# Second layernorm's normalisation moved from the scalar to the vector engine, and the shared expert's selector product removed from the expert loop

A Trainium2 kernel in raw Bass, reviewed for correctness before it was run.

## The reference

~~~python
import numpy as np
import jax
import jax.numpy as jnp
def _softmax(x, axis=-1):
    return jax.nn.softmax(x, axis=axis)
def _gelu(x):
    return jax.nn.gelu(x, approximate=True)
def _silu(x):
    return jax.nn.silu(x)
def _sigmoid(x):
    return jax.nn.sigmoid(x)
def _layernorm(x, axis=-1, eps=1e-05):
    m = jnp.mean(x, axis=axis, keepdims=True)
    v = jnp.var(x, axis=axis, keepdims=True)
    return (x - m) / jnp.sqrt(v + eps)
def _scatter_add(tgt, idx, src, axis=0):
    return tgt.at[idx].add(src)
def _segment_sum(src, seg, n):
    return jax.ops.segment_sum(src, seg, n)
kernel_name = 'mk_adaln_d1_jaxref_r8_4c14a4'
def setup_inputs(seed: int=0):
    np.random.seed(seed)
    _w = jnp.asarray
    def _L0_attn_setup():
        import jax, jax.numpy as jnp
        import numpy as np
        B, S, D = (2, 256, 128)
        H, DH = (16, 64)
        DQL, DKVL = (64, 64)
        DR = 64
        TOPK = 64
        LN_EPS = 1e-05
        ROPE_BASE = 10000.0
        def _rope_tables(seq_len, dim):
            inv_freq = 1.0 / ROPE_BASE ** (np.arange(0, dim, 2, dtype=np.float32) / dim)
            t = np.arange(seq_len, dtype=np.float32)
            freqs = np.outer(t, inv_freq)
            cos = np.concatenate([np.cos(freqs), np.cos(freqs)], -1)[:, ::2]
            sin = np.concatenate([np.sin(freqs), np.sin(freqs)], -1)[:, ::2]
            return (jnp.asarray(cos), jnp.asarray(sin))
        def _apply_rope_subspace(x, d_rope):
            s = x.shape[-2]
            cos, sin = _rope_tables(s, d_rope)
            xr, xp = (x[..., :d_rope], x[..., d_rope:])
            e, o = (xr[..., 0::2], xr[..., 1::2])
            rot = jnp.stack([e * cos - o * sin, e * sin + o * cos], axis=-1).reshape(xr.shape)
            return jnp.concatenate([rot, xp], axis=-1)
        def _reference_tuple_inner(x, w_down_q, w_down_kv, w_up_q, w_up_k, w_up_v, w_out, ln_scale, ln_bias):
            b, s, d = x.shape
            residual = x
            mu = jnp.mean(x, axis=-1, keepdims=True)
            var = jnp.mean((x - mu) ** 2, axis=-1, keepdims=True)
            h = (x - mu) * jax.lax.rsqrt(var + LN_EPS) * ln_scale + ln_bias
            c_q = h @ w_down_q.T
            c_kv = h @ w_down_kv.T
            q = (c_q @ w_up_q.T).reshape(b, s, H, DH).transpose(0, 2, 1, 3)
            k = (c_kv @ w_up_k.T).reshape(b, s, H, DH).transpose(0, 2, 1, 3)
            v = (c_kv @ w_up_v.T).reshape(b, s, H, DH).transpose(0, 2, 1, 3)
            q = _apply_rope_subspace(q, DR)
            k = _apply_rope_subspace(k, DR)
            scale = 1.0 / np.sqrt(DH).astype(np.float32)
            scores = jnp.einsum('bhqd,bhkd->bhqk', q, k) * scale
            _, indices = jax.lax.top_k(scores, min(TOPK, s))
            attn = jax.nn.softmax(scores, axis=-1)
            out = jnp.einsum('bhqk,bhkd->bhqd', attn, v)
            out = out.transpose(0, 2, 1, 3).reshape(b, s, H * DH)
            out = out @ w_out.T + residual
            return (out, indices.astype(jnp.int64))
        key = jax.random.key(seed)
        ks = jax.random.split(key, 7)
        init = lambda k, shape: jax.random.normal(k, shape, jnp.float32) * 0.02
        return {'x': jax.random.normal(ks[0], (B, S, D), jnp.float32), 'w_down_q': init(ks[1], (DQL, D)), 'w_down_kv': init(ks[2], (DKVL, D)), 'w_up_q': init(ks[3], (H * DH, DQL)), 'w_up_k': init(ks[4], (H * DH, DKVL)), 'w_up_v': init(ks[5], (H * DH, DKVL)), 'w_out': init(ks[6], (D, H * DH)), 'ln_scale': jnp.ones((D,), jnp.float32), 'ln_bias': jnp.zeros((D,), jnp.float32)}
    _L0_attn_in = _L0_attn_setup()
    def _L0_ffn_setup():
        import jax, jax.numpy as jnp
        import numpy as np
        from jax import lax
        HIDDEN = 128
        INTER = 64
        E = 64
        K = 6
        G = 8
        TG = 4
        NSH = 2
        ISH = INTER * NSH
        def _moe_forward(hidden_states, gate_w, gate_bias, eg_w, eu_w, ed_w, sg_w, su_w, sd_w):
            B, S, H = hidden_states.shape
            x = hidden_states.reshape(-1, H)
            T = x.shape[0]
            shared = jax.nn.silu(x @ sg_w.T) * (x @ su_w.T) @ sd_w.T
            logits = x @ gate_w.T
            scores = jax.nn.sigmoid(logits) + gate_bias
            group_scores = scores.reshape(T, G, E // G).max(axis=-1)
            _, sel_groups = lax.top_k(group_scores, TG)
            group_mask = jnp.zeros((T, G), scores.dtype).at[jnp.arange(T)[:, None], sel_groups].set(1.0)
            mask = jnp.repeat(group_mask, E // G, axis=1)
            masked_scores = scores * mask
            topk_w, topk_i = lax.top_k(masked_scores, K)
            topk_w = topk_w / (topk_w.sum(axis=-1, keepdims=True) + 1e-08)
            comb = jnp.zeros((T, E), x.dtype).at[jnp.arange(T)[:, None], topk_i].add(topk_w)
            h = jax.nn.silu(jnp.einsum('th,eih->eti', x, eg_w)) * jnp.einsum('th,eih->eti', x, eu_w)
            routed = jnp.einsum('eti,ehi,te->th', h, ed_w, comb)
            return (shared + routed).reshape(B, S, H)
        key = jax.random.key(seed)
        ks = jax.random.split(key, 9)
        s = 0.02
        return {'hidden_states': jax.random.normal(ks[0], (1, 128, HIDDEN), jnp.float32), 'gate_w': jax.random.normal(ks[1], (E, HIDDEN), jnp.float32) * s, 'gate_bias': jnp.zeros((E,), jnp.float32), 'eg_w': jax.random.normal(ks[2], (E, INTER, HIDDEN), jnp.float32) * s, 'eu_w': jax.random.normal(ks[3], (E, INTER, HIDDEN), jnp.float32) * s, 'ed_w': jax.random.normal(ks[4], (E, HIDDEN, INTER), jnp.float32) * s, 'sg_w': jax.random.normal(ks[5], (ISH, HIDDEN), jnp.float32) * s, 'su_w': jax.random.normal(ks[6], (ISH, HIDDEN), jnp.float32) * s, 'sd_w': jax.random.normal(ks[7], (HIDDEN, ISH), jnp.float32) * s}
    _L0_ffn_in = _L0_ffn_setup()
    _L0_c = _w((lambda *s: np.random.randn(*s).astype(np.float32) * 0.05)(8, 128))
    _L0_wmod = _w((lambda *s: np.random.randn(*s).astype(np.float32) * 0.05)(128, 6 * 128) * 128 ** (-0.5))
    _d = {'L0_attn_x': _L0_attn_in['x'], 'L0_attn_w_down_q': _L0_attn_in['w_down_q'], 'L0_attn_w_down_kv': _L0_attn_in['w_down_kv'], 'L0_attn_w_up_q': _L0_attn_in['w_up_q'], 'L0_attn_w_up_k': _L0_attn_in['w_up_k'], 'L0_attn_w_up_v': _L0_attn_in['w_up_v'], 'L0_attn_w_out': _L0_attn_in['w_out'], 'L0_attn_ln_scale': _L0_attn_in['ln_scale'], 'L0_attn_ln_bias': _L0_attn_in['ln_bias'], 'L0_ffn_gate_w': _L0_ffn_in['gate_w'], 'L0_ffn_gate_bias': _L0_ffn_in['gate_bias'], 'L0_ffn_eg_w': _L0_ffn_in['eg_w'], 'L0_ffn_eu_w': _L0_ffn_in['eu_w'], 'L0_ffn_ed_w': _L0_ffn_in['ed_w'], 'L0_ffn_sg_w': _L0_ffn_in['sg_w'], 'L0_ffn_su_w': _L0_ffn_in['su_w'], 'L0_ffn_sd_w': _L0_ffn_in['sd_w'], 'L0_c': _L0_c, 'L0_wmod': _L0_wmod}
    _x0 = _d['L0_attn_x']
    _d['L0_attn_x'] = jax.random.normal(jax.random.fold_in(jax.random.key(seed), 1), (8, 256, 128), dtype=_x0.dtype)
    del _x0
    return _d
def reference(L0_attn_x, L0_attn_w_down_q, L0_attn_w_down_kv, L0_attn_w_up_q, L0_attn_w_up_k, L0_attn_w_up_v, L0_attn_w_out, L0_attn_ln_scale, L0_attn_ln_bias, L0_ffn_gate_w, L0_ffn_gate_bias, L0_ffn_eg_w, L0_ffn_eu_w, L0_ffn_ed_w, L0_ffn_sg_w, L0_ffn_su_w, L0_ffn_sd_w, L0_c, L0_wmod):
    def _L0_attn_ref(x, w_down_q, w_down_kv, w_up_q, w_up_k, w_up_v, w_out, ln_scale, ln_bias):
        import jax, jax.numpy as jnp
        import numpy as np
        B, S, D = (2, 256, 128)
        H, DH = (16, 64)
        DQL, DKVL = (64, 64)
        DR = 64
        TOPK = 64
        LN_EPS = 1e-05
        ROPE_BASE = 10000.0
        def _rope_tables(seq_len, dim):
            inv_freq = 1.0 / ROPE_BASE ** (np.arange(0, dim, 2, dtype=np.float32) / dim)
            t = np.arange(seq_len, dtype=np.float32)
            freqs = np.outer(t, inv_freq)
            cos = np.concatenate([np.cos(freqs), np.cos(freqs)], -1)[:, ::2]
            sin = np.concatenate([np.sin(freqs), np.sin(freqs)], -1)[:, ::2]
            return (jnp.asarray(cos), jnp.asarray(sin))
        def _apply_rope_subspace(x, d_rope):
            s = x.shape[-2]
            cos, sin = _rope_tables(s, d_rope)
            xr, xp = (x[..., :d_rope], x[..., d_rope:])
            e, o = (xr[..., 0::2], xr[..., 1::2])
            rot = jnp.stack([e * cos - o * sin, e * sin + o * cos], axis=-1).reshape(xr.shape)
            return jnp.concatenate([rot, xp], axis=-1)
        def _reference_tuple_inner(x, w_down_q, w_down_kv, w_up_q, w_up_k, w_up_v, w_out, ln_scale, ln_bias):
            b, s, d = x.shape
            residual = x
            mu = jnp.mean(x, axis=-1, keepdims=True)
            var = jnp.mean((x - mu) ** 2, axis=-1, keepdims=True)
            h = (x - mu) * jax.lax.rsqrt(var + LN_EPS) * ln_scale + ln_bias
            c_q = h @ w_down_q.T
            c_kv = h @ w_down_kv.T
            q = (c_q @ w_up_q.T).reshape(b, s, H, DH).transpose(0, 2, 1, 3)
            k = (c_kv @ w_up_k.T).reshape(b, s, H, DH).transpose(0, 2, 1, 3)
            v = (c_kv @ w_up_v.T).reshape(b, s, H, DH).transpose(0, 2, 1, 3)
            q = _apply_rope_subspace(q, DR)
            k = _apply_rope_subspace(k, DR)
            scale = 1.0 / np.sqrt(DH).astype(np.float32)
            scores = jnp.einsum('bhqd,bhkd->bhqk', q, k) * scale
            _, indices = jax.lax.top_k(scores, min(TOPK, s))
            attn = jax.nn.softmax(scores, axis=-1)
            out = jnp.einsum('bhqk,bhkd->bhqd', attn, v)
            out = out.transpose(0, 2, 1, 3).reshape(b, s, H * DH)
            out = out @ w_out.T + residual
            return (out, indices.astype(jnp.int64))
        return _reference_tuple_inner(x, w_down_q, w_down_kv, w_up_q, w_up_k, w_up_v, w_out, ln_scale, ln_bias)[0]
    def _L0_ffn_ref(hidden_states, gate_w, gate_bias, eg_w, eu_w, ed_w, sg_w, su_w, sd_w):
        import jax, jax.numpy as jnp
        import numpy as np
        from jax import lax
        HIDDEN = 128
        INTER = 64
        E = 64
        K = 6
        G = 8
        TG = 4
        NSH = 2
        ISH = INTER * NSH
        def _moe_forward(hidden_states, gate_w, gate_bias, eg_w, eu_w, ed_w, sg_w, su_w, sd_w):
            B, S, H = hidden_states.shape
            x = hidden_states.reshape(-1, H)
            T = x.shape[0]
            shared = jax.nn.silu(x @ sg_w.T) * (x @ su_w.T) @ sd_w.T
            logits = x @ gate_w.T
            scores = jax.nn.sigmoid(logits) + gate_bias
            group_scores = scores.reshape(T, G, E // G).max(axis=-1)
            _, sel_groups = lax.top_k(group_scores, TG)
            group_mask = jnp.zeros((T, G), scores.dtype).at[jnp.arange(T)[:, None], sel_groups].set(1.0)
            mask = jnp.repeat(group_mask, E // G, axis=1)
            masked_scores = scores * mask
            topk_w, topk_i = lax.top_k(masked_scores, K)
            topk_w = topk_w / (topk_w.sum(axis=-1, keepdims=True) + 1e-08)
            comb = jnp.zeros((T, E), x.dtype).at[jnp.arange(T)[:, None], topk_i].add(topk_w)
            h = jax.nn.silu(jnp.einsum('th,eih->eti', x, eg_w)) * jnp.einsum('th,eih->eti', x, eu_w)
            routed = jnp.einsum('eti,ehi,te->th', h, ed_w, comb)
            return (shared + routed).reshape(B, S, H)
        return _moe_forward(hidden_states, gate_w, gate_bias, eg_w, eu_w, ed_w, sg_w, su_w, sd_w)
    x = L0_attn_x
    mod = (_silu(L0_c) @ L0_wmod).reshape(L0_c.shape[0], 6, 1, -1)
    sa, ca, ga, sb, cb, gb = (mod[:, 0], mod[:, 1], mod[:, 2], mod[:, 3], mod[:, 4], mod[:, 5])
    ga = (2 * (ga >= 0) - 1) * jnp.maximum(jnp.abs(ga), 0.25)
    gb = (2 * (gb >= 0) - 1) * jnp.maximum(jnp.abs(gb), 0.25)
    h = _layernorm(x, axis=-1) * (1 + ca) + sa
    x = x + ga * _L0_attn_ref(h, L0_attn_w_down_q, L0_attn_w_down_kv, L0_attn_w_up_q, L0_attn_w_up_k, L0_attn_w_up_v, L0_attn_w_out, L0_attn_ln_scale, L0_attn_ln_bias)
    h = _layernorm(x, axis=-1) * (1 + cb) + sb
    x = x + gb * _L0_ffn_ref(h, L0_ffn_gate_w, L0_ffn_gate_bias, L0_ffn_eg_w, L0_ffn_eu_w, L0_ffn_ed_w, L0_ffn_sg_w, L0_ffn_su_w, L0_ffn_sd_w)
    return x
_drawn_inputs = setup_inputs
def setup_inputs(seed=0):
    import zlib
    import numpy as np
    out = dict(_drawn_inputs(seed))
    spreads = {'L0_attn_ln_scale': (1.0, 0.6),
     'L0_attn_ln_bias': (0.0, 0.8),
     'L0_ffn_gate_bias': (0.0, 0.8)}
    factors = {'L0_attn_w_down_q': 8.0,
     'L0_attn_w_down_kv': 8.0,
     'L0_attn_w_up_q': 8.0,
     'L0_attn_w_up_k': 8.0,
     'L0_attn_w_up_v': 8.0,
     'L0_attn_w_out': 8.0,
     'L0_ffn_gate_w': 8.0,
     'L0_ffn_eg_w': 8.0,
     'L0_ffn_eu_w': 8.0,
     'L0_ffn_ed_w': 8.0,
     'L0_ffn_sg_w': 8.0,
     'L0_ffn_su_w': 8.0,
     'L0_ffn_sd_w': 8.0}
    for name, (base, spread) in spreads.items():
        noise = np.random.default_rng([zlib.crc32(name.encode()), seed]).standard_normal(out[name].shape)
        drawn = base * np.exp(spread * noise) if base else spread * noise
        out[name] = jnp.asarray(drawn.astype(out[name].dtype))
    for name, factor in factors.items():
        out[name] = (out[name] * factor).astype(out[name].dtype)
    return out
~~~

## The kernel before

This version passed the check below.

Parts that the change does not touch are left out, as marked.

~~~python
from contextlib import ExitStack
from itertools import count
import numpy as np
import concourse.bass as bass
from concourse import mybir
F32 = mybir.dt.float32
F32R = mybir.dt.float32r
ALU = mybir.AluOpType
ACT = mybir.ActivationFunctionType
AX = mybir.AxisListType
ds = bass.ds
P = 128
B, SEQ, D = 8, 256, 128
T = B * SEQ
NT = T // P
CH = 512
NCH = T // CH
H, DH, DL = 16, 64, 64
NP = H // 2
E, INTER, K_EXP = 64, 64, 6
G, K_GRP = 8, 4
NPAIR = 1 + E // 2
WCOL = 512
WVAL = 384
LN_EPS = 1e-5
QK_SCALE = DH ** -0.5
TAKEN = -3e38
FILLER = -2e38
SWAP = [i ^ 1 for i in range(32)]
def bcast(ap, axis, n):
    return ap.unsqueeze(axis).to_broadcast([*ap.shape[:axis], n, *ap.shape[axis:]])
def wait(eng, sem, value):
    if isinstance(value, int) and value <= 0:
        return
    eng.wait_ge(sem, value)
def chunks(eng):
    yield 0
# ... lines 38 to 68 left out
def adaln_kernel(nc, io, out):
    ctx = ExitStack()
    with ctx:
        attn_mem, ahead_mem, moe_mem = ExitStack(), ExitStack(), ExitStack()
        def sb(name, shape, dt=F32, where=ctx):
            return where.enter_context(nc.sbuf_tensor(name, shape, dt))
        def sem(name):
            return ctx.enter_context(nc.semaphore(name))
        x_sb = sb("x_sb", [P, NT, D])
        mod = sb("mod", [P, B, 6, D])
        ident = sb("ident", [P, P])
        gate_w = sb("gate_w", [P, E])
        gate_b = sb("gate_b", [P, E])
        w_raw = [sb(f"w_raw{i}", [P, WCOL]) for i in range(2)]
        w_hi = [sb(f"w_hi{i}", [P, WCOL], F32R) for i in range(2)]
        w_lo = [sb(f"w_lo{i}", [P, WCOL], F32R) for i in range(2)]
        ones = sb("ones", [P, CH], F32R)
        stats = sb("stats", [P, 10, 6])
        mv = sb("mv", [P, 10, 2])
        var_eps = sb("var_eps", [P, 10])
        rstd = sb("rstd", [P, 10])
        unused = sb("unused", [P, P])
        unused_pool = sb("unused_pool", [P, 1])
        shift_b = sb("shift_b", [P, 4])
        minus_half = sb("minus_half", [P, 4])
        h2_hi = sb("h2_hi", [P, T], F32R)
        h2_lo = sb("h2_lo", [P, T], F32R)
        comb_s = sb("comb_s", [P, T], F32R)
        h2_now = sb("h2_now", [P, 2, D])
        h2t_now = sb("h2t_now", [P, SEQ])
        scores_of = [sb(f"scores{i}", [P, 2, E + 8]) for i in range(2)]
        chosen = sb("chosen", [P, 2, E + 8])
        grp = sb("grp", [P, 2, 2 * G])
# ... lines 102 to 156 left out
        ps = ctx.enter_context(nc.psum_tensor("ps", [P, 8, CH], F32))
# ... lines 158 to 166 left out
        acc = [ps[:, 4 + i, :] for i in range(4)]
        def ring(u, c, r):
            return ps[:, (3 * c + r) % 4, :]
        in_names = ("x", "c_t", "w_mod", "w_down", "w_up", "wv_diag", "wo_t", "ln_col", "rope",
                    "ident", "gate_w", "gate_b")
        in_x = [sem(f"in_x{c}") for c in range(NCH)]
        in_s = {n: sem("in_" + n) for n in in_names[1:]}
        in_w = [sem("in_w_even"), sem("in_w_odd")]
        (c_silu, c_spread, mod_mm, mod_copied, mod_one, w_up_split_hi, w_up_split,
         wvo_mm, wvo_ready) = map(sem, (
            "c_silu", "c_spread", "mod_mm", "mod_copied", "mod_one", "w_up_split_hi", "w_up_split",
            "wvo_mm", "wvo_ready"))
        st_a, ag_a, nm_a, ml_a, h0_ready, st_b, ag_b, hn_ready, hT_mm, hT_ready, \
            lat_mm, cq_hi, ckv_hi, ckvt_ready, cq_ready, ckv_ready = map(sem, (
                "st_a", "ag_a", "nm_a", "ml_a", "h0_ready", "st_b", "ag_b", "hn_ready",
                "hT_mm", "hT_ready", "lat_mm", "cq_hi", "ckv_hi", "ckvt_ready", "cq_ready", "ckv_ready"))
        up_mm, scaled_ready, swap_ready, sin_done, qk_ready, s_mm, max_ready, neg_ready, exp_done, \
            inv_ready, probs0_ready, probs0b_ready, probs1_ready, t_mm, t0_copied, t1_copied, kv_ready, pv_mm, mix_ready, fin_mm, \
            fin_copied, gated, x2_ready = map(sem, (
                "up_mm", "scaled_ready", "swap_ready", "sin_done", "qk_ready", "s_mm", "max_ready",
                "neg_ready", "exp_done", "inv_ready", "probs0_ready", "probs0b_ready", "probs1_ready", "t_mm", "t0_copied", "t1_copied",
                "kv_ready", "pv_mm", "mix_ready", "fin_mm", "fin_copied", "gated", "x2_ready"))
        rs_a, rs_b, rs_c = ([sem(f"var_{k}"), sem(f"rstd_{k}")] for k in "abc")
        shift_ready = sem("shift_ready")
        half_ready, sign_ready, size_ready, gate_ready = map(sem, (
            "half_ready", "sign_ready", "size_ready", "gate_ready"))
        st_c, ag_c, nm_c, ml_c, h2_ready, h2t_mm, h2t_ready, h2hi_ready, h2lo_ready = map(sem, (
            "st_c", "ag_c", "nm_c", "ml_c", "h2_ready", "h2t_mm", "h2t_ready", "h2hi_ready",
            "h2lo_ready"))
        filler_ready, logit_mm, exp_ready, plus_ready, sig_ready, sc_ready, gm_ready, gtop, gtop_set, \
            gpick, gmask_ready, masked_ready, etop, etop_set, epick, comb_ready, csum_ready, ceps, \
            cinv, comb2_ready, combt_mm, combt_ready, comb_hi, combs_ready, ones_ready = map(sem, (
                "filler_ready", "logit_mm", "exp_ready", "plus_ready", "sig_ready", "sc_ready",
                "gm_ready", "gtop", "gtop_set", "gpick", "gmask_ready", "masked_ready", "etop",
                "etop_set", "epick", "comb_ready", "csum_ready", "ceps", "cinv", "comb2_ready",
                "combt_mm", "combt_ready", "comb_hi", "combs_ready", "ones_ready"))
        w_rounded, w_split, w_split_down, gate_mm, upx_mm, sel_mm, silu_ready, hu_ready, he_ready, \
            hhi_ready, hlo_ready, down_mm = map(sem, (
                "w_rounded", "w_split", "w_split_down", "gate_mm", "upx_mm", "sel_mm",
                "silu_ready", "hu_ready", "he_ready", "hhi_ready", "hlo_ready", "down_mm"))
        yt_ready, y_mm, y_gated, y_ready, stored = map(sem, (
            "yt_ready", "y_mm", "y_gated", "y_ready", "stored"))
        block = ctx.enter_context(nc.Block())
        @block.sync
        def _(sp):
# ... lines 212 to 222 left out
            for p, par, _ in pairs(sp):
                wait(sp, w_split_down, p - 1)
                sp.dma_start(w_raw[par][:, :], io["w_pairs"][ds(p, 1)].rearrange("o p n -> (o p) n")
                             ).then_inc(in_w[par], 16)
            ov = out.rearrange("(c t p) d -> c p t d", c=NCH, p=P)
            for c in range(NCH):
# ... lines 229 to 232 left out
        def _(pe):
# ... lines 234 to 240 left out
            def other_rows(batches):
                for b in batches:
                    if b >= 6:
                        pe.wait_ge(mod_copied, b + 1)
                    pe.matmul(rows_ps[b], c_rep[:, b, :], w_mod[:, 2 * D:6 * D], start=True,
                              stop=True).then_inc(mod_mm, 1)
            other_rows(range(4))
            pe.wait_ge(in_s["ident"], 16)
# ... lines 249 to 258 left out
            for c in chunks(pe):
                pe.wait_ge(hn_ready, 4 * c + 4)
                for k in range(4):
                    mm = pe.transpose(hT_ps[:, k * P:(k + 1) * P], hn[:, k, :], ident[:, :])
                mm.then_inc(hT_mm, 1)
                if isinstance(c, int) and c == NCH - 1:
                    pe.wait_ge(w_up_split, 4)
# ... lines 266 to 347 left out
            def comb_turn(b, to):
                pe.wait_ge(comb2_ready, b + 1)
                for k in range(2):
                    mm = pe.transpose(to[:, k * P:(k + 1) * P], comb_of[last(b)][:, k, :], ident[:, :])
                mm.then_inc(combt_mm, 1)
            score(0, 0, 0)
            pe.wait_ge(in_s["gate_w"], 16)
            for n, b, j in steps(pe):
# ... lines 356 to 368 left out
                for stage, by in ((score, 1), (mix, -1), (finish, -2), (project, 3), (turn, 0)):
# ... lines 370 to 372 left out
                    if at:
                        stage(n + by, *at)
            mix(B * NP - 1, B - 1, NP - 1)
            finish(B * NP - 2, B - 1, NP - 2)
            finish(B * NP - 1, B - 1, NP - 1)
            route(B - 2)
            def product(bank, w, par, cols, c, first=True, last=True):
                for a, x, k in ((w_hi, h2_hi, 0), (w_hi, h2_lo, 1), (w_lo, h2_hi, 2)):
                    mm = pe.matmul(bank, a[par][:, cols], x[:, c * CH:(c + 1) * CH],
                                   start=(k == 0), stop=(k == 2))
                return mm
            def down(u, c, par, first, last):
                pe.wait_ge(hlo_ready, u + 1)
                wcols = slice(256, 384)
                for a, x, k in ((w_hi, h_hi, 0), (w_hi, h_lo, 1), (w_lo, h_hi, 2)):
                    mm = pe.matmul(acc[c], a[par][:, wcols], x[c][:, :], start=(first and k == 0),
                                   stop=(last and k == 2), skip_group_check=True)
                mm.then_inc(down_mm, 1)
            pe.wait_ge(ones_ready, 2)
            for p, par, _ in pairs(pe):
                shared = isinstance(p, int) and p == 0
                pe.wait_ge(w_split, p + 1)
                for c in range(NCH):
                    u = p * NCH + c
                    wait(pe, he_ready, u - 1)
                    if shared:
                        pe.wait_ge(h2lo_ready, 2 * c + 2)
                    product(ring(u, c, 0), None, par, slice(0, 128), c).then_inc(gate_mm, 1)
                    wait(pe, silu_ready, u)
                    product(ring(u, c, 1), None, par, slice(128, 256), c).then_inc(upx_mm, 1)
                    wait(pe, hu_ready, u)
                    if isinstance(p, int) and p == 1:
                        pe.wait_ge(combs_ready, 2 * c + 2)
                    right = ones[:, :] if shared else comb_s[:, c * CH:(c + 1) * CH]
                    pe.matmul(ring(u, c, 2), w_hi[par][:, 384:512], right, start=True,
                              stop=True).then_inc(sel_mm, 1)
                    if shared and c == 1:
                        pe.wait_ge(exp_ready, B - 1)
                        h2_turn(B - 1)
                    if shared and c == 2:
                        route(B - 1)
                    if shared and c < 2:
                        continue
                    if isinstance(p, int) and p == 1:
                        if c == 0:
                            pe.wait_ge(exp_ready, B)
                        elif c == 1:
                            comb_turn(B - 2, ps[:, 7, 0:SEQ])
                            continue
                        elif c == 2:
                            pe.wait_ge(combt_ready, B - 1)
                            comb_turn(B - 1, ps[:, 7, SEQ:2 * SEQ])
                            pe.wait_ge(combt_ready, B)
                            down(u - 3, 3, 0, True, False)
                    if shared and c == 2:
                        pe.wait_ge(t1_copied, B * NP)
                    if c == 2:
                        pe.wait_ge(w_split_down, p + 1)
                    down(u - 2, (c - 2) % 4, par if c >= 2 else 1 - par,
                         isinstance(p, int) and u - 2 < NCH, False)
            U = NPAIR * NCH
            for c in range(NCH):
                if c < 2:
                    down(U - 2 + c, 2 + c, 0, False, True)
                pe.wait_ge(yt_ready, c + 1)
                for k in range(4):
                    mm = pe.transpose(ps[:, c, k * P:(k + 1) * P], y_t[c % 2][:, k * P:(k + 1) * P],
                                      ident[:, :])
                mm.then_inc(y_mm, 1)
        @block.vector
        def _(dve):
            word = count()
            def wait_by_memset(sem, value):
                dve.wait_ge(sem, value)
                at = next(word) % P
                dve.memset(unused[:, at:at + 1], 0.0)
            def layernorm_stats(src, k0, st, ag, rs, done, tiles=4):
                for k in range(tiles):
                    dve.bn_stats(stats[:, k0 + k, :], src(k)).then_inc(st, 1)
                wait_by_memset(st, tiles * done + tiles)
                for k in range(tiles):
                    dve.bn_aggr(mv[:, k0 + k, :], stats[:, k0 + k, :]).then_inc(ag, 1)
                dve.wait_ge(ag, tiles * done + tiles)
                dve.tensor_scalar(var_eps[:, k0:k0 + tiles], mv[:, k0:k0 + tiles, 1], LN_EPS, None,
                                  ALU.add).then_inc(rs[0], 1)
            def normalise(dst, src, k0, rs, done, ready, tiles=4):
                dve.wait_ge(rs[1], done + 1)
                for k in range(tiles):
                    dve.tensor_scalar(dst(k), src(k), mv[:, k0 + k, 0:1], rstd[:, k0 + k:k0 + k + 1],
                                      ALU.subtract, ALU.mult).then_inc(ready, 1)
            dve.wait_ge(c_silu, 1)
            dve.tensor_copy(c_rep[:, :, :], c_t[:, :].unsqueeze(2).to_broadcast([P, B, P])
# ... lines 465 to 469 left out
            def latent_low(c):
                for bank, lat, hi, ready in ((0, cq, cq_hi, cq_ready), (1, ckv, ckv_hi, ckv_ready)):
                    dve.wait_ge(hi, c + 1)
                    dve.tensor_tensor(lat[DL:P, ds(c * CH, CH)], lat_ps[bank][DL:P, :],
                                      lat[DL:P, ds(c * CH, CH)], ALU.subtract).then_inc(ready, 1)
            def x_tile(c, k):
                return x_sb[:, ds(c * 4 + k, 1), :]
            def h0_tile(c, k):
                return h0[:, ds(c * 4 + k, 1), :]
            def stats_a(c):
                layernorm_stats(lambda k: x_tile(c, k), 0, st_a, ag_a, rs_a, c)
            def rotate(n, b, j):
                dve.wait_ge(up_mm, n + 1)
                wait(dve, qk_ready, n - 1)
                dve.tensor_tensor(scaled[j % 2][:, :].rearrange("p (a t) -> p a t", a=2),
                                  up_ps[j % 2].rearrange("p (a t) -> p a t", a=2),
                                  bcast(rope[:, 0, :], 1, 2), ALU.mult).then_inc(scaled_ready, 1)
                dve.stream_shuffle(swapped[j % 2][:, :], up_ps[j % 2], SWAP).then_inc(swap_ready, 1)
            dve.wait_ge(in_x[0], 16)
            stats_a(0)
            for c in chunks(dve):
                normalise(lambda k: h0_tile(c, k), lambda k: x_tile(c, k), 0, rs_a, c, nm_a)
                if isinstance(c, int) and c == 0:
                    one_more(slice(0, 2), 1, 1)
                    dve.wait_ge(mod_one, 1)
                wait(dve, hn_ready, 4 * c)
                dve.wait_ge(nm_a, 4 * c + 4)
                h0c = h0[:, ds(c * 4, 4), :].rearrange("p (b t) d -> p b t d", t=2)
                dve.tensor_tensor(h0c, h0c, bcast(mod[:, ds(c * 2, 2), 1, :], 2, 2), ALU.mult
                                  ).then_inc(ml_a, 1)
                dve.wait_ge(ml_a, c + 1)
                dve.tensor_tensor(h0c, h0c, bcast(mod[:, ds(c * 2, 2), 0, :], 2, 2), ALU.add
                                  ).then_inc(h0_ready, 1)
                wait_by_memset(h0_ready, c + 1)
                layernorm_stats(lambda k: h0_tile(c, k), 4, st_b, ag_b, rs_b, c)
                if isinstance(c, int) and c == 0:
                    for k in range(1, NCH):
                        dve.wait_ge(in_x[k], 16)
                if not (isinstance(c, int) and c > 0):
                    stats_a(c + 1)
                dve.wait_ge(rs_b[1], c + 1)
                dve.scalar_tensor_tensor(shift_b[:, :], mv[:, 4:8, 0], -1.0, rstd[:, 4:8], ALU.mult,
                                         ALU.mult).then_inc(shift_ready, 1)
                if isinstance(c, int) and c == 0:
                    one_more(slice(2, B), 1, B // 2)
                    dve.wait_ge(mod_one, 2)
                else:
                    latent_low(c - 1)
            dve.wait_ge(in_s["rope"], 16)
            for n in range(3):
                rotate(n, 0, n)
            latent_low(NCH - 1)
            def gates(j):
# ... lines 523 to 529 left out
                elif j % 3 == 1:
                    dve.wait_ge(sign_ready, i + 1)
                    dve.scalar_tensor_tensor(gate_size[:, :, :], gate, 4.0, gate_sign[:, :, :],
                                             ALU.mult, ALU.mult).then_inc(size_ready, 1)
                else:
                    dve.wait_ge(size_ready, i + 1)
                    dve.scalar_tensor_tensor(gate, gate_size[:, :, :], 0.5, gate_sign[:, :, :],
                                             ALU.max, ALU.mult).then_inc(gate_ready, 1)
                    dve.wait_ge(gate_ready, i + 1)
            def maximum(n, b, j):
                for h in range(2):
# ... lines 541 to 545 left out
                    dve.tensor_scalar(neg_max[j % 2][:, rows], row_max[j % 2][:, rows], -QK_SCALE, None,
                                      ALU.mult).then_inc(neg_ready, 1)
            def invert(n, b, j):
                dve.wait_ge(exp_done, 4 * n + 4)
                dve.reciprocal(inv_sum[j % 2][:, :], row_sum[j % 2][:, :]).then_inc(inv_ready, 1)
                dve.wait_ge(inv_ready, n + 1)
                dve.tensor_scalar(probs[j % 2][:, 0, :], probs[j % 2][:, 0, :],
                                  inv_sum[j % 2][:, 0:1], None, ALU.mult).then_inc(probs0_ready, 1)
            def output(b):
                dve.wait_ge(fin_mm, NP * b + NP)
                dve.wait_ge(x2_ready, b + 1)
                dve.tensor_tensor(att_y[:, :, :], f_ps.rearrange("p (t d) -> p t d", t=2),
                                  h0[:, ds(b * 2, 2), :], ALU.add).then_inc(fin_copied, 1)
            def h2_stats(b):
                wait_by_memset(x2_ready, b + 2)
# ... lines 561 to 602 left out
            def mask_groups(b):
# ... lines 604 to 607 left out
                dve.tensor_tensor(by_group(b), by_group(b),
                                  grp_mask[:, :, :].unsqueeze(3).to_broadcast([P, 2, G, E // G]),
                                  ALU.mult).then_inc(masked_ready, 1)
            def choose_experts(b):
                wait_by_memset(masked_ready, b + 1)
                take(chosen, exp_top, scores_of[last(b)], E, K_EXP, etop, etop_set, epick, b)
            def weights_sum(b):
                dve.wait_ge(epick, 2 * b + 2)
                dve.scalar_tensor_tensor(comb[:, :, :], chosen[:, :, 0:E], TAKEN, all_scores(b), ALU.is_equal,
                                         ALU.mult).then_inc(comb_ready, 1)
                dve.wait_ge(comb_ready, b + 1)
                dve.tensor_reduce(comb_sum[:, :], comb[:, :, :], AX.X, ALU.add).then_inc(csum_ready, 1)
                dve.wait_ge(csum_ready, b + 1)
                dve.tensor_scalar(comb_sum[:, :], comb_sum[:, :], 1e-8, None, ALU.add).then_inc(ceps, 1)
                dve.wait_ge(ceps, b + 1)
                dve.reciprocal(comb_inv[:, :], comb_sum[:, :]).then_inc(cinv, 1)
            def expert_weights(b):
                dve.wait_ge(cinv, b + 1)
                if not last(b):
                    wait(dve, combt_mm, b)
                for half in range(2):
                    ins = dve.tensor_tensor(comb_of[last(b)][:, :, half * E:(half + 1) * E], comb[:, :, :],
                                            comb_inv[:, :].unsqueeze(2).to_broadcast([P, 2, E]),
                                            ALU.mult)
                ins.then_inc(comb2_ready, 1)
            def comb_low(b):
                dve.wait_ge(comb_hi, b + 1)
                cs = comb_s[E:P, ds(b * SEQ, SEQ)]
                dve.tensor_tensor(cs, combt_now[E:P, :], cs, ALU.subtract).then_inc(combs_ready, 1)
            maximum(0, 0, 0)
            invert(0, 0, 0)
            dve.wait_ge(in_s["gate_b"], 16)
            dve.wait_ge(filler_ready, 4)
            for n, b, j in steps(dve):
                if later(b, j, 1):
                    maximum(n + 1, *later(b, j, 1))
                if isinstance(b, int) and b == 0:
                    if j < 6:
                        gates(j)
                    elif j == 6:
                        one_more(slice(0, B), 4, B // 2 + B)
                        dve.wait_ge(mod_one, 3)
                    else:
                        dve.wait_ge(in_w[0], 16)
                        dve.tensor_copy(w_hi[0][:, :], w_raw[0][:, :]).then_inc(w_rounded, 1)
                for stage, when, by in ((sigmoid, 0, 2), (group_scores, 1, 2), (choose_groups, 1, 2),
                                        (mask_groups, 2, 2), (choose_experts, 2, 2), (h2_stats, 3, 1),
# ... lines 655 to 665 left out
            h2_stats(B - 1)
            def round_weights(par, value):
                dve.wait_ge(in_w[par], value)
                dve.tensor_copy(w_hi[par][:, :], w_raw[par][:, :]).then_inc(w_rounded, 1)
            for p, par, loads in pairs(dve):
                for c in range(NCH):
                    u = p * NCH + c
                    if c == (3 if isinstance(p, int) and p == 1 else 2) and loads is not None:
                        wait(dve, down_mm, NCH * p)
                        round_weights(1 - par, 16 * loads)
                    dve.wait_ge(upx_mm, u + 1)
                    dve.wait_ge(silu_ready, u + 1)
                    dve.tensor_tensor(h_u[c][:, :], ring(u, c, 1), silu_g[c][:, :], ALU.mult
                                      ).then_inc(hu_ready, 1)
                    for stage, when, b in ((comb_low, 6, 6),):
                        if isinstance(u, int) and u == when:
                            stage(b)
                    dve.wait_ge(sel_mm, u + 1)
                    dve.wait_ge(hu_ready, u + 1)
                    wait(dve, hlo_ready, u - 3)
                    dve.tensor_tensor(h_e[c][:, :], ring(u, c, 2), h_u[c][:, :], ALU.mult
                                      ).then_inc(he_ready, 1)
                    for stage, when, b in ((h2_scale, 0, 7), (h2_shift, 0, 7),
                                           (group_scores, 1, 6), (choose_groups, 1, 6),
                                           (mask_groups, 1, 6), (choose_experts, 2, 6),
                                           (sigmoid, 2, 7), (group_scores, 2, 7), (weights_sum, 3, 6),
                                           (expert_weights, 3, 6), (choose_groups, 3, 7),
                                           (mask_groups, 4, 7), (choose_experts, 4, 7),
                                           (weights_sum, 5, 7), (expert_weights, 5, 7),
                                           (comb_low, 6, 7)):
                        if isinstance(u, int) and u == when:
                            stage(b)
            for c in range(NCH):
                dve.wait_ge(y_mm, c + 1)
                dve.tensor_tensor(y[c][:, :, :].rearrange("p (b t) d -> p b t d", t=2),
                                  ps[:, c, :].rearrange("p (b t d) -> p b t d", t=2, d=D),
                                  bcast(mod[:, 2 * c:2 * c + 2, 5, :], 2, 2), ALU.mult
                                  ).then_inc(y_gated, 1)
                dve.wait_ge(y_gated, c + 1)
# ... lines 705 to 707 left out
        def _(act):
# ... lines 709 to 715 left out
                for b in batches:
                    act.wait_ge(mod_mm, B // 2 + b + 1)
                    act.copy(mod[:, b, 2:6, :].rearrange("p a d -> p (a d)"), rows_ps[b]
                             ).then_inc(mod_copied, 1)
            act.wait_ge(in_s["w_up"], 16)
            act.copy(w_up_hi[:, :, :], w_up[:, :, :]).then_inc(w_up_split_hi, 1)
            other_rows(range(4))
            act.wait_ge(in_s["ln_col"], 16)
            for c in chunks(act):
                act.wait_ge(shift_ready, c + 1)
                wait(act, hT_mm, c)
                for k in range(4):
                    act.activation(hn[:, k:k + 1, :], h0[:, ds(c * 4 + k, 1), :], ACT.Identity,
                                   bias=shift_b[:, k:k + 1], scale=rstd[:, 4 + k:5 + k]
                                   ).then_inc(hn_ready, 1)
                act.wait_ge(hT_mm, c + 1)
                wait(act, lat_mm, c)
                act.activation(hT[:, :], hT_ps, ACT.Identity, bias=ln_col[:, 1:2],
                               scale=ln_col[:, 0:1]).then_inc(hT_ready, 1)
                act.wait_ge(lat_mm, c + 1)
                act.copy(cq[:, ds(c * CH, CH)], lat_ps[0]).then_inc(cq_hi, 1)
                act.copy(ckv[:, ds(c * CH, CH)], lat_ps[1]).then_inc(ckv_hi, 1)
                act.copy(ckv_tok[:, ds(c * 4, 4), :], tok_ps[:, 0:4 * DL].rearrange(
                    "p (t d) -> p t d", t=4)).then_inc(ckvt_ready, 1)
                if isinstance(c, int) and c == 0:
                    other_rows(range(4, B))
                if isinstance(c, int) and c == NCH - 1:
                    act.wait_ge(wvo_mm, 1)
                    act.copy(w_vo[:, :, :], ps[:, 6:8, :].rearrange("p a (b d) -> p (a b) d", d=D)
                             ).then_inc(wvo_ready, 1)
            def exponent(n, b, j):
                wait(act, t_mm, 2 * (n - 1))
                wait(act, inv_ready, n - 1)
                for i in range(4):
                    if i % 2 == 0:
                        act.wait_ge(neg_ready, 2 * n + i // 2 + 1)
                    act.activation(probs[j % 2][:, i, :], s_ps[:, i, :], ACT.Exp,
                                   bias=neg_max[j % 2][:, i:i + 1], scale=QK_SCALE,
                                   accum_out=row_sum[j % 2][:, i:i + 1]).then_inc(exp_done, 1)
            def normalise(n, b, j):
                act.wait_ge(inv_ready, n + 1)
                act.activation(probs[j % 2][:, 1, :], probs[j % 2][:, 1, :], ACT.Copy,
                               scale=inv_sum[j % 2][:, 1:2]).then_inc(probs0b_ready, 1)
            def copy_turned(n, b, j):
                wait(act, pv_mm, n - 1)
# ... lines 761 to 763 left out
            def copy_mix(n, b, j):
                act.wait_ge(pv_mm, n + 1)
                wait(act, fin_mm, n - 1)
                act.copy(mix_t[j % 2][:, :], o_ps[:, 0:SEQ]).then_inc(mix_ready, 1)
            def copy_h2t(b):
                act.wait_ge(h2t_mm, b + 1)
# ... lines 770 to 772 left out
            def h2_high(b):
                act.wait_ge(h2t_ready, b + 1)
                act.copy(h2_hi[:, ds(b * SEQ, SEQ)], h2t_now[:, :]).then_inc(h2hi_ready, 1)
            def logit_exp(b):
                act.wait_ge(logit_mm, b + 1)
                if not last(b):
                    wait(act, comb2_ready, b)
                act.activation(scores_of[last(b)][:, :, 0:E], side_ps[:, 0:2 * E].rearrange("p (t e) -> p t e", e=E),
                               ACT.Exp, scale=-1.0).then_inc(exp_ready, 1)
            def latents_now(n, b):
                wait(act, pv_mm, n)
                act.copy(kv_now[:, :, :], ckv_tok[:, ds(b * 2, 2), :]).then_inc(kv_ready, 1)
            def copy_combt(b, of):
                act.wait_ge(combt_mm, b + 1)
                wait(act, combs_ready, b)
                act.copy(combt_now[:, :], of).then_inc(combt_ready, 1)
            def comb_high(b):
                act.wait_ge(combt_ready, b + 1)
                act.copy(comb_s[:, ds(b * SEQ, SEQ)], combt_now[:, :]).then_inc(comb_hi, 1)
            exponent(0, 0, 0)
            normalise(0, 0, 0)
# ... lines 794 to 813 left out
            def silu(u, c):
                act.wait_ge(gate_mm, u + 1)
                wait(act, hu_ready, u - 3)
                act.activation(silu_g[c][:, :], ring(u, c, 0), ACT.Silu).then_inc(silu_ready, 1)
            def split_high(u, c):
                act.wait_ge(he_ready, u + 1)
                wait(act, down_mm, u - 3)
                act.copy(h_hi[c][:, :], h_e[c][:, :]).then_inc(hhi_ready, 1)
            for p, par, _ in pairs(act):
                first = isinstance(p, int) and p == 0
                for c in range(NCH):
# ... lines 825 to 833 left out
                    if isinstance(u, int) and u == 6:
                        for k in range(2):
                            copy_combt(B - 2 + k, ps[:, 7, k * SEQ:(k + 1) * SEQ])
                            comb_high(B - 2 + k)
            for c in range(NCH):
# ... lines 839 to 841 left out
                wait(act, y_mm, c - 1)
                act.copy(y_t[c % 2][:, :], acc[c]).then_inc(yt_ready, 1)
        @block.gpsimd
        def _(pool):
            pool.memset(minus_half[:, :], -0.5).then_inc(half_ready, 1)
            pool.memset(unused_pool[:, :], 0.0).then_inc(x2_ready, 1)
            for i in range(2):
                pool.memset(scores_of[i][:, :, E:E + 8], FILLER).then_inc(filler_ready, 1)
            pool.memset(grp[:, :, G:2 * G], FILLER).then_inc(filler_ready, 1)
            pool.memset(combt_now[:, :], 1.0).then_inc(filler_ready, 1)
            pool.wait_ge(filler_ready, 4)
            for k in range(2):
                pool.tensor_copy(ones[:, k * SEQ:(k + 1) * SEQ], combt_now[:, :]).then_inc(ones_ready, 1)
            pool.wait_ge(half_ready, 1)
            def inverse_root(rs, k0, done, tiles=4):
                pool.wait_ge(rs[0], done + 1)
                at = slice(k0, k0 + tiles)
                pool.tensor_tensor(rstd[:, at], var_eps[:, at], minus_half[:, 0:tiles], ALU.pow
                                   ).then_inc(rs[1], 1)
            def up_low(piece):
                at = (slice(None), piece // 2, slice((piece % 2) * CH, (piece % 2 + 1) * CH))
                pool.tensor_tensor(w_up_lo[at], w_up[at], w_up_hi[at], ALU.subtract
                                   ).then_inc(w_up_split, 1)
            def rotate(n, b, j):
                pool.wait_ge(swap_ready, n + 1)
                sw = swapped[j % 2][:, :].rearrange("p (a t) -> p a t", a=2)
                pool.tensor_tensor(sw, sw, bcast(rope[:, 1, :], 1, 2), ALU.mult).then_inc(sin_done, 1)
                pool.wait_ge(scaled_ready, n + 1)
                pool.wait_ge(sin_done, n + 1)
# ... lines 871 to 883 left out
            for n in range(3):
                rotate(n, 0, n)
            def normalise(n, b, j):
                pool.wait_ge(inv_ready, n + 1)
                pool.tensor_tensor(probs[j % 2][:, 2:4, :], probs[j % 2][:, 2:4, :],
# ... lines 889 to 899 left out
            def h2_low(b):
                pool.wait_ge(h2hi_ready, b + 1)
                cols = ds(b * SEQ, SEQ)
                pool.tensor_tensor(h2_lo[:, cols], h2t_now[:, :], h2_hi[:, cols], ALU.subtract
                                   ).then_inc(h2lo_ready, 1)
            def weights_low(p, par, cols, split):
                pool.wait_ge(w_rounded, p + 1)
                pool.tensor_tensor(w_lo[par][:, cols], w_raw[par][:, cols], w_hi[par][:, cols],
# ... lines 908 to 927 left out
            def split_low(u, c):
                pool.wait_ge(hhi_ready, u + 1)
                wait(pool, down_mm, u - 3)
                pool.tensor_tensor(h_lo[c][:, :], h_e[c][:, :], h_hi[c][:, :], ALU.subtract
                                   ).then_inc(hlo_ready, 1)
            for p, par, loads in pairs(pool):
                for c in range(NCH):
# ... lines 935 to 949 left out
def kernel(**inputs):
# ... lines 951 to 966 left out
    f["wo_t"] = a["L0_attn_w_out"].T.reshape(NP, P, D).transpose(1, 0, 2)
    f["ln_col"] = np.stack([a["L0_attn_ln_scale"], a["L0_attn_ln_bias"]], 1)
    f["rope"] = rope_tables()
    f["ident"] = np.eye(P, dtype=np.float32)
    f["gate_w"] = a["L0_ffn_gate_w"].T
    f["gate_b"] = a["L0_ffn_gate_bias"].reshape(1, E)
    w = np.zeros((NPAIR, P, WCOL), np.float32)
    w[0, :, 0:128] = a["L0_ffn_sg_w"].T
    w[0, :, 128:256] = a["L0_ffn_su_w"].T
    w[0, :, 384:512] = 1.0 / P
    w[0, :, 256:384] = a["L0_ffn_sd_w"].T
    w[1:, :, 0:128] = a["L0_ffn_eg_w"].reshape(E // 2, P, D).transpose(0, 2, 1)
    w[1:, :, 128:256] = a["L0_ffn_eu_w"].reshape(E // 2, P, D).transpose(0, 2, 1)
    for e in range(E):
        at = slice(WVAL + INTER * (e % 2), WVAL + INTER * (e % 2 + 1))
        w[1 + e // 2, e, at] = 1.0
        w[1 + e // 2, E + e, at] = 1.0
    w[1:, :, 256:384] = a["L0_ffn_ed_w"].transpose(0, 2, 1).reshape(E // 2, P, D)
    f["w_pairs"] = w
    nc = bacc.Bacc("TRN2", target_bir_lowering=False, num_devices=1)
    arrays, io = {}, {}
    for name, v in f.items():
        v = np.ascontiguousarray(v)
        arrays["in_" + name] = v
        io[name] = nc.dram_tensor("in_" + name, v.shape, F32, kind="ExternalInput").ap()
    out = nc.dram_tensor("out_0", (T, D), F32, kind="ExternalOutput").ap()
# ... lines 993 to 996 left out
~~~

## The change

The second normalisation of each attention chunk is now done by the vector engine with the same `normalise` helper as the first, straight from `mv` and `rstd`, so `shift_b`, its semaphore and four activations per chunk go away. In the expert loop the shared expert always has weight one, so its selector matmul against `ones` and the multiplication by that result are dropped. Its gated product goes directly into `h_e`, and a small memset that waits for that write signals `he_ready`. The `ones` buffer, its fill on the pool engine and the 1/P weight block are removed with it.

~~~diff
--- before.py
+++ after.py
@@ -81,16 +81,14 @@
         gate_b = sb("gate_b", [P, E])
         w_raw = [sb(f"w_raw{i}", [P, WCOL]) for i in range(2)]
         w_hi = [sb(f"w_hi{i}", [P, WCOL], F32R) for i in range(2)]
         w_lo = [sb(f"w_lo{i}", [P, WCOL], F32R) for i in range(2)]
-        ones = sb("ones", [P, CH], F32R)
         stats = sb("stats", [P, 10, 6])
         mv = sb("mv", [P, 10, 2])
         var_eps = sb("var_eps", [P, 10])
         rstd = sb("rstd", [P, 10])
         unused = sb("unused", [P, P])
         unused_pool = sb("unused_pool", [P, 1])
-        shift_b = sb("shift_b", [P, 4])
         minus_half = sb("minus_half", [P, 4])
         h2_hi = sb("h2_hi", [P, T], F32R)
         h2_lo = sb("h2_lo", [P, T], F32R)
         comb_s = sb("comb_s", [P, T], F32R)
@@ -186,21 +184,20 @@
                 "up_mm", "scaled_ready", "swap_ready", "sin_done", "qk_ready", "s_mm", "max_ready",
                 "neg_ready", "exp_done", "inv_ready", "probs0_ready", "probs0b_ready", "probs1_ready", "t_mm", "t0_copied", "t1_copied",
                 "kv_ready", "pv_mm", "mix_ready", "fin_mm", "fin_copied", "gated", "x2_ready"))
         rs_a, rs_b, rs_c = ([sem(f"var_{k}"), sem(f"rstd_{k}")] for k in "abc")
-        shift_ready = sem("shift_ready")
         half_ready, sign_ready, size_ready, gate_ready = map(sem, (
             "half_ready", "sign_ready", "size_ready", "gate_ready"))
         st_c, ag_c, nm_c, ml_c, h2_ready, h2t_mm, h2t_ready, h2hi_ready, h2lo_ready = map(sem, (
             "st_c", "ag_c", "nm_c", "ml_c", "h2_ready", "h2t_mm", "h2t_ready", "h2hi_ready",
             "h2lo_ready"))
         filler_ready, logit_mm, exp_ready, plus_ready, sig_ready, sc_ready, gm_ready, gtop, gtop_set, \
             gpick, gmask_ready, masked_ready, etop, etop_set, epick, comb_ready, csum_ready, ceps, \
-            cinv, comb2_ready, combt_mm, combt_ready, comb_hi, combs_ready, ones_ready = map(sem, (
+            cinv, comb2_ready, combt_mm, combt_ready, comb_hi, combs_ready = map(sem, (
                 "filler_ready", "logit_mm", "exp_ready", "plus_ready", "sig_ready", "sc_ready",
                 "gm_ready", "gtop", "gtop_set", "gpick", "gmask_ready", "masked_ready", "etop",
                 "etop_set", "epick", "comb_ready", "csum_ready", "ceps", "cinv", "comb2_ready",
-                "combt_mm", "combt_ready", "comb_hi", "combs_ready", "ones_ready"))
+                "combt_mm", "combt_ready", "comb_hi", "combs_ready"))
         w_rounded, w_split, w_split_down, gate_mm, upx_mm, sel_mm, silu_ready, hu_ready, he_ready, \
             hhi_ready, hlo_ready, down_mm = map(sem, (
                 "w_rounded", "w_split", "w_split_down", "gate_mm", "upx_mm", "sel_mm",
                 "silu_ready", "hu_ready", "he_ready", "hhi_ready", "hlo_ready", "down_mm"))
@@ -387,9 +384,8 @@
                 for a, x, k in ((w_hi, h_hi, 0), (w_hi, h_lo, 1), (w_lo, h_hi, 2)):
                     mm = pe.matmul(acc[c], a[par][:, wcols], x[c][:, :], start=(first and k == 0),
                                    stop=(last and k == 2), skip_group_check=True)
                 mm.then_inc(down_mm, 1)
-            pe.wait_ge(ones_ready, 2)
             for p, par, _ in pairs(pe):
                 shared = isinstance(p, int) and p == 0
                 pe.wait_ge(w_split, p + 1)
                 for c in range(NCH):
@@ -399,14 +395,14 @@
                         pe.wait_ge(h2lo_ready, 2 * c + 2)
                     product(ring(u, c, 0), None, par, slice(0, 128), c).then_inc(gate_mm, 1)
                     wait(pe, silu_ready, u)
                     product(ring(u, c, 1), None, par, slice(128, 256), c).then_inc(upx_mm, 1)
-                    wait(pe, hu_ready, u)
-                    if isinstance(p, int) and p == 1:
-                        pe.wait_ge(combs_ready, 2 * c + 2)
-                    right = ones[:, :] if shared else comb_s[:, c * CH:(c + 1) * CH]
-                    pe.matmul(ring(u, c, 2), w_hi[par][:, 384:512], right, start=True,
-                              stop=True).then_inc(sel_mm, 1)
+                    if not shared:
+                        wait(pe, hu_ready, u)
+                        if isinstance(p, int) and p == 1:
+                            pe.wait_ge(combs_ready, 2 * c + 2)
+                        pe.matmul(ring(u, c, 2), w_hi[par][:, 384:512], comb_s[:, c * CH:(c + 1) * CH],
+                                  start=True, stop=True).then_inc(sel_mm, 1)
                     if shared and c == 1:
                         pe.wait_ge(exp_ready, B - 1)
                         h2_turn(B - 1)
                     if shared and c == 2:
@@ -444,9 +440,9 @@
             word = count()
             def wait_by_memset(sem, value):
                 dve.wait_ge(sem, value)
                 at = next(word) % P
-                dve.memset(unused[:, at:at + 1], 0.0)
+                return dve.memset(unused[:, at:at + 1], 0.0)
             def layernorm_stats(src, k0, st, ag, rs, done, tiles=4):
                 for k in range(tiles):
                     dve.bn_stats(stats[:, k0 + k, :], src(k)).then_inc(st, 1)
                 wait_by_memset(st, tiles * done + tiles)
@@ -491,9 +487,8 @@
                 normalise(lambda k: h0_tile(c, k), lambda k: x_tile(c, k), 0, rs_a, c, nm_a)
                 if isinstance(c, int) and c == 0:
                     one_more(slice(0, 2), 1, 1)
                     dve.wait_ge(mod_one, 1)
-                wait(dve, hn_ready, 4 * c)
                 dve.wait_ge(nm_a, 4 * c + 4)
                 h0c = h0[:, ds(c * 4, 4), :].rearrange("p (b t) d -> p b t d", t=2)
                 dve.tensor_tensor(h0c, h0c, bcast(mod[:, ds(c * 2, 2), 1, :], 2, 2), ALU.mult
                                   ).then_inc(ml_a, 1)
@@ -506,11 +501,10 @@
                     for k in range(1, NCH):
                         dve.wait_ge(in_x[k], 16)
                 if not (isinstance(c, int) and c > 0):
                     stats_a(c + 1)
-                dve.wait_ge(rs_b[1], c + 1)
-                dve.scalar_tensor_tensor(shift_b[:, :], mv[:, 4:8, 0], -1.0, rstd[:, 4:8], ALU.mult,
-                                         ALU.mult).then_inc(shift_ready, 1)
+                wait(dve, hT_mm, c)
+                normalise(lambda k: hn[:, k:k + 1, :], lambda k: h0_tile(c, k), 4, rs_b, c, hn_ready)
                 if isinstance(c, int) and c == 0:
                     one_more(slice(2, B), 1, B // 2)
                     dve.wait_ge(mod_one, 2)
                 else:
@@ -636,9 +630,9 @@
                 dve.tensor_tensor(cs, combt_now[E:P, :], cs, ALU.subtract).then_inc(combs_ready, 1)
             maximum(0, 0, 0)
             invert(0, 0, 0)
             dve.wait_ge(in_s["gate_b"], 16)
-            dve.wait_ge(filler_ready, 4)
+            dve.wait_ge(filler_ready, 3)
             for n, b, j in steps(dve):
                 if later(b, j, 1):
                     maximum(n + 1, *later(b, j, 1))
                 if isinstance(b, int) and b == 0:
@@ -674,18 +668,22 @@
                         wait(dve, down_mm, NCH * p)
                         round_weights(1 - par, 16 * loads)
                     dve.wait_ge(upx_mm, u + 1)
                     dve.wait_ge(silu_ready, u + 1)
-                    dve.tensor_tensor(h_u[c][:, :], ring(u, c, 1), silu_g[c][:, :], ALU.mult
-                                      ).then_inc(hu_ready, 1)
+                    shared = isinstance(p, int) and p == 0
+                    dve.tensor_tensor((h_e if shared else h_u)[c][:, :], ring(u, c, 1),
+                                      silu_g[c][:, :], ALU.mult).then_inc(hu_ready, 1)
                     for stage, when, b in ((comb_low, 6, 6),):
                         if isinstance(u, int) and u == when:
                             stage(b)
-                    dve.wait_ge(sel_mm, u + 1)
-                    dve.wait_ge(hu_ready, u + 1)
-                    wait(dve, hlo_ready, u - 3)
-                    dve.tensor_tensor(h_e[c][:, :], ring(u, c, 2), h_u[c][:, :], ALU.mult
-                                      ).then_inc(he_ready, 1)
+                    if shared:
+                        wait_by_memset(hu_ready, u + 1).then_inc(he_ready, 1)
+                    else:
+                        dve.wait_ge(sel_mm, u + 1 - NCH)
+                        dve.wait_ge(hu_ready, u + 1)
+                        wait(dve, hlo_ready, u - 3)
+                        dve.tensor_tensor(h_e[c][:, :], ring(u, c, 2), h_u[c][:, :], ALU.mult
+                                          ).then_inc(he_ready, 1)
                     for stage, when, b in ((h2_scale, 0, 7), (h2_shift, 0, 7),
                                            (group_scores, 1, 6), (choose_groups, 1, 6),
                                            (mask_groups, 1, 6), (choose_experts, 2, 6),
                                            (sigmoid, 2, 7), (group_scores, 2, 7), (weights_sum, 3, 6),
@@ -721,14 +719,8 @@
             act.copy(w_up_hi[:, :, :], w_up[:, :, :]).then_inc(w_up_split_hi, 1)
             other_rows(range(4))
             act.wait_ge(in_s["ln_col"], 16)
             for c in chunks(act):
-                act.wait_ge(shift_ready, c + 1)
-                wait(act, hT_mm, c)
-                for k in range(4):
-                    act.activation(hn[:, k:k + 1, :], h0[:, ds(c * 4 + k, 1), :], ACT.Identity,
-                                   bias=shift_b[:, k:k + 1], scale=rstd[:, 4 + k:5 + k]
-                                   ).then_inc(hn_ready, 1)
                 act.wait_ge(hT_mm, c + 1)
                 wait(act, lat_mm, c)
                 act.activation(hT[:, :], hT_ps, ACT.Identity, bias=ln_col[:, 1:2],
                                scale=ln_col[:, 0:1]).then_inc(hT_ready, 1)
@@ -847,12 +839,8 @@
             pool.memset(unused_pool[:, :], 0.0).then_inc(x2_ready, 1)
             for i in range(2):
                 pool.memset(scores_of[i][:, :, E:E + 8], FILLER).then_inc(filler_ready, 1)
             pool.memset(grp[:, :, G:2 * G], FILLER).then_inc(filler_ready, 1)
-            pool.memset(combt_now[:, :], 1.0).then_inc(filler_ready, 1)
-            pool.wait_ge(filler_ready, 4)
-            for k in range(2):
-                pool.tensor_copy(ones[:, k * SEQ:(k + 1) * SEQ], combt_now[:, :]).then_inc(ones_ready, 1)
             pool.wait_ge(half_ready, 1)
             def inverse_root(rs, k0, done, tiles=4):
                 pool.wait_ge(rs[0], done + 1)
                 at = slice(k0, k0 + tiles)
@@ -972,9 +960,8 @@
     f["gate_b"] = a["L0_ffn_gate_bias"].reshape(1, E)
     w = np.zeros((NPAIR, P, WCOL), np.float32)
     w[0, :, 0:128] = a["L0_ffn_sg_w"].T
     w[0, :, 128:256] = a["L0_ffn_su_w"].T
-    w[0, :, 384:512] = 1.0 / P
     w[0, :, 256:384] = a["L0_ffn_sd_w"].T
     w[1:, :, 0:128] = a["L0_ffn_eg_w"].reshape(E // 2, P, D).transpose(0, 2, 1)
     w[1:, :, 128:256] = a["L0_ffn_eu_w"].reshape(E // 2, P, D).transpose(0, 2, 1)
     for e in range(E):
~~~

## The check

The check is the build for the chip, then a run in the instruction-level simulator with its race detector on. The run must end, and the outputs must be finite and agree with the reference within bounds. The ways it can end:

A. it passes
B. a data race: two accesses to the same memory (SBUF, PSUM or DRAM) that nothing orders, a PSUM bank conflict among them
C. a semaphore race: a wait that different increments can meet, or an increment or clear that is not ordered with a wait and can change what the wait sees
D. deadlock or hang: instructions wait on each other for ever, whether the build finds the cycle, the simulator stops, or the run times out
E. NaN or inf turns up in an output or on the way
F. wrong values: finite, but they differ from the reference by more than the check allows
G. a read of memory that was never written or still holds another tile's data, or an access out of bounds
H. the build refuses the kernel: no space, an operand or instruction that the hardware rules do not allow, or a check of the builder such as low-precision accumulation
I. the chip stops the program with an error

## The review, before the run

**hn.** The vector engine now writes `hn` and PE reads it.
- `wait(dve, hT_mm, c)` keeps chunk c's write behind the transposes of chunk c-1. `hn_ready` still gains four per chunk against PE's `4 * c + 4`.
- The inputs are ordered. `h0` is covered by `wait_by_memset(h0_ready, c + 1)`, `mv` by the `ag` wait in `layernorm_stats`, and `rstd` by the `rs[1]` wait in `normalise`.
- These waits are needed. The Trainium skill's VectorE page says consecutive vector instructions do not make a read-after-write safe on their own.

**The dropped `wait(dve, hn_ready, 4 * c)`.** It kept chunk c from overwriting statistics that ACT was still using for chunk c-1. Those reads are now on DVE.
- Before `bn_aggr` rewrites `mv[:, 4:8]`, DVE waits for `nm_a` at `4 * c + 4`. Those increments come from instructions issued after the old `hn` writes.
- Pool rewrites `rstd[:, 4:8]` only after `rs_b[0]`, which a still later DVE instruction raises.
- This relies on a later completion on an engine covering earlier ones. The passing code already relies on it: in `expert_weights`, only the second half increments `comb2_ready`.

**What PE used to learn from ACT through `hn_ready`.** This deserves the least trust. The wait used to prove that ACT had finished everything before its `hn` activations; now it proves DVE progress.
- For `hT_ps`, `lat_ps` and `tok_ps` between chunks, the latent products consume `hT`, so PE must wait for `hT_ready`. ACT raises that for chunk c after its chunk c-1 copies, including the token copy.
- At chunk 0 the transposes write `hT_ps` before that wait, while ACT may still be copying `rows_ps` out. The bank map and PE's lines before the loop are not shown.
- `other_rows` has its own `mod_copied` wait for `b >= 6`. After an ACT-raised `hn_ready` that wait would be redundant, because ACT copies rows 0 to 3 first. This suggests the bank reuse has explicit waits, but does not prove it.
- The Trainium skill's PSUM page says an unordered pair on one bank and quadrant collides even at different addresses, so a missing wait would be a race.

**Deadlock in the chunk loop.** DVE at chunk c needs `hT_mm >= c`. PE reaches it from `hn_ready = 4c`, raised one chunk earlier. `latent_low(c-1)` stays after the normalisation and needs only chunk c-1 from PE and ACT. There is no cycle.

**Expert semaphores.** There are 33 pairs of four chunks.
- `hu_ready` and `he_ready` still get one increment per u. For u = 0..3 the memset waits for `hu_ready >= u + 1`, so `h_e[c]` is complete when ACT sees `he_ready >= u + 1`.
- `sel_mm` starts at u = 4. After u it stands at u - 3, and DVE waits for `u + 1 - NCH`, the same number.

**PSUM ring with the selector slots empty.** Banks go by `(3c + r) % 4`.
- Gate at u = 3 takes bank 1, last used by up(0). `he_ready >= 2` implies that read is done.
- Up(3) takes bank 2 after gate(2), covered by `silu_ready >= 3`.
- Gate at u = 4 takes bank 0, last used by up(1), covered by `he_ready >= 3`.
- Selector at u = 4 takes bank 2 after up(3), covered by `hu_ready >= 4`.
- The first shared use of bank 2 is now later than before, so attention readers are no nearer.

**h_e reuse.** At u = 4, `hlo_ready >= 1` holds back the second write until Pool, and ACT before it, have read the first. In pair 0 the write follows `upx_mm` instead of `sel_mm`; PE acquired nothing between the two that frees that memory.

**Removed PE waits on `hu_ready` in pair 0.** `h2_turn(B - 1)` consumes DVE's `h2_now`, and `down` waits for `hlo_ready`, which follows `he_ready`. Both lie past the attention phase.

**Initialisation.** Fillers are now two for `scores_of` and one for `grp`, matching `filler_ready, 3`. `combt_now` is fully written by `copy_combt` before any read. The zero selector block of pair 0 is not read by any matmul.

**Numerics.** The old selector was 128 × 1/128 = 1, so the shared product is unchanged. `(h0 - mean) * rstd` equals the old affine form up to rounding.

Chances: A 0.80, B 0.11, C 0.02, D 0.03, E 0.005, F 0.015, G 0.01, H 0.01, I 0.00.

Forecast: A

## The result

The version passed the check.

## Which parts matter

Each of these was run through the same check:

- the change without its part at lines 640 to 687 (from `dve.wait_ge(filler_ready, 4)`) of the kernel before: deadlocked ("DeadlockException: Deadlock detected! / simulate(): machine quiescent with 35 timeline(s) still parked — deadlock: /   core 0 I-2415: parked on SemWait { wait: SyncWait { sync_type: semaphore, id: 184, ant_name: Some("filler_ready"), wait_mode: sem_ge_imm, wait_value: Some(4), wait_reg: None }, receive_overhead_ns: 11 }")

## Why

**The filler count, which a run decides.** Pool raises `filler_ready` at the head of its program: once for each of the two `scores_of` tiles and once for `grp`, so three times. The fourth increment came from `pool.memset(combt_now[:, :], 1.0)`, removed along with `ones`. DVE's wait comes after `invert(0, 0, 0)` and before its `steps` loop, and it now reads `dve.wait_ge(filler_ready, 3)`.

The run that kept the old lines 640 to 687 deadlocked on `filler_ready` with `wait_value: Some(4)`. Pool's three increments come at the head of its program and DVE's wait comes later in DVE's own. No engine was holding back a fourth increment, because none is left in the program.

That run put the old expert-loop lines of DVE back too. Since it stopped at the filler wait, it says nothing about them.

**`he_ready` in pair 0.** The gated product goes straight into `h_e[c]` and raises `hu_ready`. Then `wait_by_memset(hu_ready, u + 1).then_inc(he_ready, 1)` raises `he_ready` only after that product has completed. ACT's `split_high` waits for `he_ready` at `u + 1`, so it reads a finished tile.

**`sel_mm`.** PE now raises it only when `not shared`, first at u = 4. DVE waits for `u + 1 - NCH`: 1 at u = 4, 2 at u = 5. With the old `u + 1`, DVE at u = 4 would wait for 5 while PE had raised 1. PE needs `he_ready` to go on, so both would stop within a few trips (not run).

**The PSUM ring with empty selector slots.** Banks follow `(3 * c + r) % 4`.
- Gate at u = 3 takes bank 1 from the up product of u = 0, behind `he_ready >= 2`.
- Up at u = 3 takes bank 2 from the gate product of u = 2, behind `silu_ready >= 3`.
- The selector at u = 4 takes bank 2 from the up product of u = 3, behind `hu_ready >= 4`.

**Reuse of `h_e`.** The four writes of pair 0 go to four different tiles. The next write to `h_e[0]`, at u = 4, waits for `hlo_ready >= 1`. Pool raises that after its own read, and Pool had waited for ACT's `hhi_ready`.

**`hn`.** DVE is the only writer. `wait(dve, hT_mm, c)` keeps chunk c behind the transposes of chunk c - 1, and PE's `pe.wait_ge(hn_ready, 4 * c + 4)` matches four increments per chunk. Without the first wait, DVE could overwrite `hn` while PE still read it (not run).

Dropping `wait(dve, hn_ready, 4 * c)` fits because ACT no longer reads `rstd[:, 4:8]` or `shift_b`; DVE already read `rstd[:, 4:8]` and `mv[:, 4:8]`. Before `bn_aggr` rewrites `mv[:, 4:8]`, DVE waits for `nm_a` at `4 * c + 4`, raised by instructions issued after the earlier `hn` writes. Pool rewrites that part of `rstd` only after `rs_b[0]`, which DVE raises after the earlier `hn` writes.

**Values.** The old selector product was 128 × 1/128 = 1 for every column. Dropping it leaves the shared term unchanged.

**Not settled.** No run isolates the `hn` move, the `sel_mm` offset or the memset signal. They are supported only by the whole version passing and by the lines above. For chunk 0's transposes and ACT's copies of `rows_ps`, the bank map lies in lines left out; the pass with the race detector on is the evidence there.

## On a chip

The pass says nothing about speed. By the Trainium skill's SBUF page, an fp32 `tensor_scalar` on DVE that enters a two-port mode locks GpSimd out of the shared port pair for the whole instruction, so the `hn` work now on DVE may delay Pool's `inverse_root` or `up_low`. Pool's `rotate` waits for `swap_ready`, which DVE raises only after the chunk loop, so it does not overlap that work. Nothing shown measures this.

## The review in hindsight

The forecast was right. The step that decided it was counting each changed semaphore against its wait. "Fillers are now two for `scores_of` and one for `grp`, matching `filler_ready, 3`" is the count that the run with a part left out confirms, since a wait for 4 deadlocks. The same method gave "After u it stands at u - 3, and DVE waits for `u + 1 - NCH`, the same number", and it closed the ring banks one by one.

The review placed least trust in what PE used to learn from ACT through `hn_ready`. That was a fair choice: moving a signal to another engine can drop an ordering that no line states. It inferred from `if b >= 6` and from the need for `hT_ready` that explicit waits exist, and it said this was not proof. The pass is consistent with the inference.

One small weakness is weight. The filler count, the one place a run shows to be fatal when wrong, got a single sentence under initialisation, while the deadlock paragraph covered only the chunk loop.

## What to carry to other kernels

When a buffer and its fill are deleted, look for increments that went with the fill and recount every wait on that semaphore: here a wait left at 4 against three remaining increments deadlocked. When a step is skipped for the first trips of a loop, shift the waits on its semaphore by the number of skipped increments, here one per skipped trip. When one VectorE instruction's result must be finished before a later one uses it, put a semaphore wait or an explicit drain between them, because, as the review noted, program order alone does not make a same-engine read-after-write safe.
